# Attention sweep: where the G-context product is issued on the tensor engine, and the vector engine's per-tick schedule

A Trainium2 kernel in raw Bass, reviewed for correctness before it was run.

## The reference

~~~python
import numpy as np
import jax
import jax.numpy as jnp
def _softmax(x, axis=-1):
    return jax.nn.softmax(x, axis=axis)
def _gelu(x):
    return jax.nn.gelu(x, approximate=True)
def _silu(x):
    return jax.nn.silu(x)
def _sigmoid(x):
    return jax.nn.sigmoid(x)
def _layernorm(x, axis=-1, eps=1e-05):
    m = jnp.mean(x, axis=axis, keepdims=True)
    v = jnp.var(x, axis=axis, keepdims=True)
    return (x - m) / jnp.sqrt(v + eps)
def _scatter_add(tgt, idx, src, axis=0):
    return tgt.at[idx].add(src)
def _segment_sum(src, seg, n):
    return jax.ops.segment_sum(src, seg, n)
kernel_name = 'mk_xattn_ffn_d1_seqx_r4_d671fd'
def setup_inputs(seed: int=0):
    np.random.seed(seed)
    _w = jnp.asarray
    def _rec_inputs():
        import jax
        import jax.numpy as jnp
        _rk = jax.random.key(seed)
        x = -0.000125 + 0.9999 * jax.random.normal(jax.random.fold_in(_rk, 1), (64, 128, 512), jnp.float32)
        _lenS = 128 - jax.random.randint(jax.random.fold_in(_rk, 7), (64,), 0, max(1, 128 // 4) + 1, jnp.int32)
        _lenS2 = 128 - jax.random.randint(jax.random.fold_in(_rk, 8), (64,), 0, max(1, 128 // 4) + 1, jnp.int32)
        _ctx_2048P = jax.random.normal(jax.random.fold_in(_rk, 11), (64, 16, 512), jnp.float32)
        _ctx_2048c = jax.random.dirichlet(jax.random.fold_in(_rk, 511), 0.3 * jnp.ones((16,), jnp.float32), (64, 128))
        _ctx_2048t = jnp.einsum('bsk,bkd->bsd', _ctx_2048c, _ctx_2048P)
        _ctx_2048t = _ctx_2048t * jax.lax.rsqrt(jnp.mean(jnp.square(_ctx_2048t)) + 1e-12) * 0.953939
        ctx_2048 = -0.000514642 + 1.00011 * (_ctx_2048t + 0.3 * jax.random.normal(jax.random.fold_in(_rk, 611), (64, 128, 512), jnp.float32))
        _validS = jnp.arange(128)[None, :] < _lenS[:, None]
        _validS2 = jnp.arange(128)[None, :] < _lenS2[:, None]
        _causal = jnp.tril(jnp.ones((128, 128), dtype=bool))
        mask_BxS2_bk0 = jnp.logical_not(jnp.broadcast_to(_validS2[:, :], (64, 128)))
        return (x, ctx_2048, mask_BxS2_bk0)
    x, ctx_2048, mask_BxS2_bk0 = _rec_inputs()
    def _L0_xattn_setup():
        import jax, jax.numpy as jnp
        import numpy as np
        key = jax.random.key(seed)
        k1, k2, k3 = jax.random.split(key, 3)
        B, S, D, M = (8, 512, 512, 128)
        hidden_states = jax.random.normal(k1, (B, S, D), dtype=jnp.float32)
        memory_tokens = jax.random.normal(k2, (B, M, D), dtype=jnp.float32)
        memory_mask = jax.random.randint(k3, (B, M), 0, 2).astype(jnp.bool_)
        return {'hidden_states': hidden_states, 'memory_tokens': memory_tokens, 'memory_mask': memory_mask}
    _L0_xattn_all = _L0_xattn_setup()
    _L0_xattn_in = {k: v for k, v in _L0_xattn_all.items() if k in ()}
    del _L0_xattn_all
    def _L0_ffn_setup():
        import jax, jax.numpy as jnp
        import numpy as np
        B, S, H = (4, 512, 512)
        E = 8
        F = H // E
        TOPK = 2
        LORA_R = 16
        LORA_SCALE = 1.0
        key = jax.random.key(seed)
        ks = jax.random.split(key, 7)
        x = jax.random.normal(ks[0], (B, S, H), dtype=jnp.float32)
        G = jax.random.normal(ks[1], (H, E), dtype=jnp.float32)
        gate_w = jax.random.normal(ks[2], (E, F, H), dtype=jnp.float32) * np.float32(np.sqrt(2.0 / H))
        up_w = jax.random.normal(ks[3], (E, F, H), dtype=jnp.float32) * np.float32(np.sqrt(2.0 / H))
        down_w = jax.random.normal(ks[4], (E, H, F), dtype=jnp.float32) * np.float32(np.sqrt(2.0 / F))
        lora_A = jax.random.normal(ks[5], (E, LORA_R, H), dtype=jnp.float32) * np.float32(np.sqrt(2.0 / H))
        lora_B = jax.random.normal(ks[6], (E, H, LORA_R), dtype=jnp.float32) * np.float32(np.sqrt(2.0 / LORA_R))
        return {'x': x, 'G': G, 'gate_w': gate_w, 'up_w': up_w, 'down_w': down_w, 'lora_A': lora_A, 'lora_B': lora_B}
    _L0_ffn_all = _L0_ffn_setup()
    _L0_ffn_in = {k: v for k, v in _L0_ffn_all.items() if k in ('G', 'gate_w', 'up_w', 'down_w', 'lora_A', 'lora_B')}
    del _L0_ffn_all
    return {'x': x, 'ctx_2048': ctx_2048, 'mask_BxS2_bk0': mask_BxS2_bk0, 'L0_ffn_G': _L0_ffn_in['G'], 'L0_ffn_gate_w': _L0_ffn_in['gate_w'], 'L0_ffn_up_w': _L0_ffn_in['up_w'], 'L0_ffn_down_w': _L0_ffn_in['down_w'], 'L0_ffn_lora_A': _L0_ffn_in['lora_A'], 'L0_ffn_lora_B': _L0_ffn_in['lora_B']}
def reference(x, ctx_2048, mask_BxS2_bk0, L0_ffn_G, L0_ffn_gate_w, L0_ffn_up_w, L0_ffn_down_w, L0_ffn_lora_A, L0_ffn_lora_B):
    import jax
    import jax.numpy as jnp
    def _L0_xattn_ref(hidden_states, memory_tokens, memory_mask):
        import jax, jax.numpy as jnp
        import numpy as np
        B, S, D = hidden_states.shape
        scale = 1.0 / jnp.sqrt(jnp.asarray(D, hidden_states.dtype))
        scores = jnp.einsum('bsd,bmd->bsm', hidden_states, memory_tokens) * scale
        neg_inf = jnp.asarray(-1e+30, scores.dtype)
        scores = jnp.where(memory_mask[:, None, :], scores, neg_inf)
        attn = jax.nn.softmax(scores, axis=-1)
        readout = jnp.einsum('bsm,bmd->bsd', attn, memory_tokens)
        valid_b = jnp.any(memory_mask, axis=-1)
        out = jnp.where(valid_b[:, None, None], readout, jnp.zeros_like(readout))
        return out
    def _L0_ffn_ref(x, G, gate_w, up_w, down_w, lora_A, lora_B):
        import jax, jax.numpy as jnp
        import numpy as np
        B, S, H = (4, 512, 512)
        E = 8
        F = H // E
        TOPK = 2
        LORA_R = 16
        LORA_SCALE = 1.0
        scores = jax.nn.softmax(jnp.einsum('bsh,he->bse', x, G), axis=-1)
        value, indices = jax.lax.top_k(scores, TOPK)
        onehot = jax.nn.one_hot(indices, E, dtype=value.dtype)
        w = jnp.einsum('bsk,bske->bse', value, onehot)
        gate = jax.nn.silu(jnp.einsum('bsh,efh->bsef', x, gate_w))
        up = jnp.einsum('bsh,efh->bsef', x, up_w)
        gated = gate * up
        out = jnp.einsum('bsef,bse,ehf->bsh', gated, w, down_w)
        lr = jnp.einsum('bsh,erh->bser', x, lora_A)
        out = out + LORA_SCALE * jnp.einsum('bser,bse,ehr->bsh', lr, w, lora_B)
        return out
    x = x + _L0_xattn_ref(_layernorm(x, axis=-1), ctx_2048, mask_BxS2_bk0)
    x = x + _L0_ffn_ref(_layernorm(x, axis=-1), L0_ffn_G, L0_ffn_gate_w, L0_ffn_up_w, L0_ffn_down_w, L0_ffn_lora_A, L0_ffn_lora_B)
    return x
_drawn_inputs = setup_inputs
def setup_inputs(seed=0):
    import zlib
    import numpy as np
    out = dict(_drawn_inputs(seed))
    spreads = {}
    factors = {}
    for name, (base, spread) in spreads.items():
        noise = np.random.default_rng([zlib.crc32(name.encode()), seed]).standard_normal(out[name].shape)
        drawn = base * np.exp(spread * noise) if base else spread * noise
        out[name] = jnp.asarray(drawn.astype(out[name].dtype))
    for name, factor in factors.items():
        out[name] = (out[name] * factor).astype(out[name].dtype)
    return out
~~~

## The kernel before

This version passed the check below.

Parts that the change does not touch are left out, as marked.

~~~python
from contextlib import ExitStack
import numpy as np
import concourse.bass as bass
from concourse import mybir
F32 = mybir.dt.float32
F32R = mybir.dt.float32r
BF16 = mybir.dt.bfloat16
I32 = mybir.dt.int32
U32 = mybir.dt.uint32
U8 = mybir.dt.uint8
ALU = mybir.AluOpType
ACT = mybir.ActivationFunctionType
AX = mybir.AxisListType
B, S, D = 64, 128, 512
P = 128
KD = D // P
E, FE, R = 8, 64, 16
TOK = B * S
EPS = 1e-5
BIG = 1e30
SCALE = 1.0 / np.sqrt(float(D))
TB = 4
NB = B // TB
EP = E - 1
REGION = TOK + 2 * P
PADS = [REGION * e + P for e in range(EP)]
FIRST = [at + P for at in PADS]
NOWHERE = EP * REGION
ROWS = NOWHERE + P
XW, SHIFT, RSTD, W1, ROW1, W2, ROW2, TOKEN = 520, 512, 513, 514, 515, 516, 517, 518
ZW = D + XW
NQ = TOK // P + EP - 1
GU = 2 * FE + R
WE = KD * GU
Q = FE // 2
KG = 3 * Q
assert 2 * R == Q
BA = 11
KA = TB * BA - (EP - 1)
COVER = TB * BA + 2 * EP
KEPT = 64
GB, EB = 4, 3
assert E <= 1 << EB
GROUPS = [range(at, min(at + GB, hi)) for lo, hi in ((0, KA), (KA, NQ)) for at in range(lo, hi, GB)]
EARLY_GROUPS = -(-KA // GB)
assert COVER <= NQ
GP = 32
SEG = 3 * E
MR = 8
SPREAD_AT = {2: 12, 3: 20, 4: 27, 5: 36, 6: 44, 7: 51}
SWEEP = B + 2
WARM = 44, 12
SUMS_AT = sorted([*range(TB * 2 + 3, B, TB), B - 6, B - 2])
assert len(SUMS_AT) == 2 * E
TICKS = 2 * NQ + 3
TALLY, EARLY_TABLE = TB * BA + 4, TB * BA + 10
RANKED, SHARED, PACE, TABLE, SKIP = 1, 5, 3, 27, 34
RX, RC, RE = 11, 6, 16
assert RC % 2 == 0
CG, CT = D, D + E
CW = CT + KD * (S + E)
RO, RS = 9, 12
RI = RO + RS
IDENT, BEFORE, BASE, ROW0, LAST0, IOTA, NEXT, PART, SIGN, LOW, IDS, STRIPS, PACK = np.cumsum(
    [0, P, P, 2 * E, 2 * E, 2 * E, E, SEG, 1, 1, 1, TB, 2 * E]).tolist()
NCONST = PACK + len(GROUPS)
def xattn_moe(nc, x, cc, mask, wg, dn, dn_rest, g, consts, out):
    with ExitStack() as stack:
        def sb_of(held, name, shape, dt=F32):
            return held.enter_context(nc.sbuf_tensor(name, [P] + shape, dt))
        def sb(name, shape, dt=F32):
            return sb_of(stack, name, shape, dt)
        def sem(name):
            return stack.enter_context(nc.semaphore(name))
        def bank(name):
            return stack.enter_context(nc.psum_tensor(name, [P, 512], F32))
        bank0, bank1, bank2, bank3 = (bank(f"bank{i}") for i in range(4))
        rd_ps = [stack.enter_context(nc.psum_tensor(f"rd{i}", [P, 1024], F32)) for i in range(2)]
        RD, RG = 256, 768
        xT_ps, sc_ps, pT_ps, rt_ps = bank0, bank1, bank2, bank3
        GMEAN, TABLES, OVER, PROD, STRIP = 128, (64, 256), 448, 0, 128
# ... lines 82 to 100 left out
        Z = 16
# ... lines 102 to 135 left out
        mask_rows = nc.dram_tensor("mask_rows", (B, S), BF16).ap()
        x1_rows = nc.dram_tensor("x1_rows", (ROWS, XW), F32).ap()
        z_rows = nc.dram_tensor("z_rows", (ROWS, ZW), F32).ap()
# ... lines 139 to 173 left out
        MOMENTS = 6
# ... lines 175 to 185 left out
        def read_ahead(t):
            return {0: [], 1: [4, 5], 2: [6, 7], 3: [8, 9]}.get(t, [t + 6] if t + 6 < B else [])
        def in_sweep(t, stage):
            return 0 <= t - stage < B
        def blocks_of(i):
# ... lines 191 to 197 left out
        def _(sp):
# ... lines 199 to 214 left out
            load_cc(2)
            load_x(6)
            load_cc(3)
            load_x(7)
            load_x(8)
            load_cc(4)
            load_x(9)
            load_x(10)
            load_cc(5)
            for n in range(5, B):
                if n == 7:
                    sp.wait_ge(bias_ready, 2)
                    sp.dma_start(mask_rows[:], bias[0:B, 0:S]).then_inc(mask_kept, 16)
                for i in [i for i, at in SPREAD_AT.items() if at == n]:
                    sp.wait_ge(mask_kept, 16)
                    sp.dma_start(spread(i), bass.AP(tensor=mask_rows.tensor, offset=i * MR * S, ap=[[0, P], [1, MR * S]])).then_inc(mask_spread[i], 16)
                if n + 1 < B:
                    load_cc(n + 1)
                if n + 6 < B:
                    load_x(n + 6)
                if n % 6 == 1 and (n - 7) // 6 in range(E):
                    e = (n - 7) // 6
                    sp.dma_start(wg_sb[:, e, :], wg[:, e, :]).then_inc(wg_loaded, 16)
                if n % 6 == 4 and (n - 10) // 6 in range(E):
                    at = (PADS + [NOWHERE])[(n - 10) // 6]
                    if n == 10:
                        sp.wait_ge(pad_set, 2)
                    sp.dma_start(x1_rows[at:at + P, :], pad[:, D:ZW]).then_inc(padded[0], 16)
                if n + 6 in SUMS_AT:
                    i = SUMS_AT.index(n + 6)
                    if i % 2 == 0:
                        sp.dma_start(dn_part(i).bitcast(F32), dn[:, i // 2, :]).then_inc(dn_loaded, 16)
                    else:
                        sp.dma_start(dn_part(i)[KG:P, :].bitcast(F32), dn_rest[:, i // 2, :]).then_inc(dn_loaded, 16)
            def load_block(q):
                k, at = divmod(q, NQ)
                first = sp.value_load(first_row[KEPT:KEPT + 1, k, at:at + 1], min_val=0, max_val=ROWS - P)
                if q >= RI:
                    sp.wait_ge(row_left[q % RI], left(q, RI))
                if k == 0:
                    sp.dma_start(rows_of(q)[:, D:ZW], x1_rows[bass.ds(first, P), :]).then_inc(row_loaded[q % RI], 16)
                else:
                    sp.dma_start(rows_of(q), z_rows[bass.ds(first, P), :]).then_inc(row_loaded[q % RI], 16)
            def scattered(batches):
                for i in range(RE // TB):
                    sp.wait_ge(x1_scattered[i], all_left(batches, i, RE // TB) * TB)
            def blocks_left(n):
                for i in range(RI):
                    sp.wait_ge(row_left[i], all_left(n, i, RI))
            sp.wait_ge(tabT_ready, 1)
            sp.wait_ge(padded[0], 16 * E)
            scattered(BA)
            sp.wait_ge(masked_ready, 6 * MR)
            for q in range(2 * NQ):
                if q == RO:
                    for row in PADS + [NOWHERE]:
                        sp.dma_start(z_rows[row:row + P, :], pad[:]).then_inc(padded[1], 16)
                    sp.wait_ge(x1_ready, B)
                    sp.wait_ge(dn_ready, 2 * E)
                if q == KA:
                    sp.wait_ge(tabT_ready, 2)
                    scattered(NB)
                if q == NQ:
                    blocks_left(COVER)
                    sp.wait_ge(padded[1], 16 * E)
                if q == NQ + KA:
                    blocks_left(NQ)
                load_block(q)
            blocks_left(2 * NQ)
        @block.tensor
        def _(pe):
            def turn_x(n):
                pe.wait_ge(xn_ready, n + 1)
                if n >= 1:
                    pe.wait_ge(xnT_ready, n)
                for k in range(KD):
                    mm = pe.transpose(xT_ps[:, k * P:(k + 1) * P], xn[:, n % 2, k * P:(k + 1) * P], ident)
                mm.then_inc(xT_done, 1)
            def by_feature(n, k, width):
                at = CT + k * (S + E)
                return cc_sb[:, n % RC, at:at + width]
            def scores(n):
                pe.wait_ge(xnT_ready, n + 1)
                pe.wait_ge(cc_loaded[n % RC], 16 * (n // RC + 1))
                if n >= 1:
                    pe.wait_ge(masked_ready, n)
                    pe.wait_ge(part_ready, n)
                else:
                    pe.wait_ge(bias_ready, 2)
                    pe.wait_ge(before_ready, 1)
                if n < 2 * MR:
                    pe.matmul(sc_ps[:, 0:S + E], tile_of[:, n:n + 1].broadcast_to([P, S]), bias[:], start=True, stop=False)
                for k in range(KD):
                    if k == KD // 2 and n >= 1:
                        turn_prob(n - 1)
                        if n % 2 == 1:
                            context_by_g(n // 2)
                    mm = pe.matmul(sc_ps[:, 0:S + E], xnT[:, n % 2, k, :], by_feature(n, k, S + E), start=(n >= 2 * MR and k == 0), stop=(k == KD - 1))
                mm.then_inc(scores_done, 1)
            def strips_by_g(i):
                for n in (2 * i, 2 * i + 1):
                    pe.wait_ge(cc_loaded[n % RC], 16 * (n // RC + 1))
                if i == 0:
                    pe.wait_ge(g_centred, 2)
                else:
                    pe.wait_ge(x1_ready, 2 * i - 1)
                for k in range(0, KD, 2):
                    for j in range(4):
                        mm = pe.matmul(rd_ps[0][j * GP:(j + 1) * GP, STRIP:STRIP + S], g_strip[:, k + j % 2, :], by_feature(2 * i + j // 2, k + j % 2, S),
                                       start=(k == 0), stop=(k == KD - 2))
                mm.then_inc(strips_done, 1)
            def context_by_g(i):
                pe.wait_ge(strips_ready, i + 1)
                pe.matmul(rd_ps[0][:, PROD:PROD + 2 * E], g_parts[:], const_sb[:, STRIPS:STRIPS + 2 * E], start=True, stop=True).then_inc(prod_done, 1)
            def mean_g():
                pe.wait_ge(avg_set, 1)
                pe.wait_ge(g_loaded, 16)
                for k in range(KD):
                    mm = pe.matmul(pT_ps[:, GMEAN:GMEAN + E], avg, g_sb[:, k, :], start=(k == 0), stop=(k == KD - 1))
                mm.then_inc(mean_done, 1)
            def turn_prob(n):
                pe.wait_ge(prob_ready, n + 1)
                if n >= 1:
                    pe.wait_ge(pT_ready, n)
                pe.transpose(pT_ps[:, 0:S], prob[:, n % 2, :], ident).then_inc(pT_done, 1)
            def readout(n):
                pe.wait_ge(pT_ready, n + 1)
                pe.wait_ge(prod_ready, n // 2 + 1)
                if n >= 2:
                    pe.wait_ge(x1_ready, n - 1)
                pe.matmul(rd_ps[n % 2][:, RD:512], pT[:, n % 2, :], cc_sb[:, n % RC, 0:512 - RD], start=True, stop=True)
                pe.matmul(rd_ps[n % 2][:, 512:RG + E], pT[:, n % 2, :], cc_sb[:, n % RC, 512 - RD:CT], start=True, stop=True).then_inc(readout_done, 1)
            def add_rest(m):
                pe.wait_ge(place_ready, m + 1)
                if m == 0:
                    pe.wait_ge(after_set, 1)
                counted, chosen = rt_ps[:, 0:TB * 2 * E], hot[:, m % 2, :, :].rearrange("p b f -> p (b f)")
                mm = pe.matmul(counted, after[:], chosen, start=False, stop=False, skip_group_check=True)
                for ahead in range(1, TB):
                    mm = pe.matmul(counted[:, 0:(TB - ahead) * 2 * E], ones[:], chosen[:, ahead * 2 * E:], start=False, stop=(ahead == TB - 1), skip_group_check=True)
                return mm
            def rank(m):
                counted, chosen = rt_ps[:, 0:TB * 2 * E], hot[:, m % 2, :, :].rearrange("p b f -> p (b f)")
                pe.wait_ge(hot_ready, m + 1)
                if m == 0:
                    pe.wait_ge(before_ready, 3)
                    pe.matmul(counted, ones[:], base[:].rearrange("p (b f) -> p b f", b=1).broadcast_to([P, TB, 2 * E]), start=True, stop=False, skip_group_check=True)
                elif m == BA:
                    pe.wait_ge(tab_step, 1)
                else:
                    if m > BA:
                        pe.wait_ge(tabT_ready, 1)
                    add_rest(m - 1)
                mm = pe.matmul(counted, before[:], chosen, start=False, stop=False, skip_group_check=True)
                for back in range(1, TB):
                    mm = pe.matmul(counted[:, back * 2 * E:], ones[:], chosen[:, 0:(TB - back) * 2 * E], start=False, stop=(back == TB - 1), skip_group_check=True)
                mm.then_inc(count_done, 1)
            def total(m):
                add_rest(m - 1).then_inc(total_done, 1)
            def turn_table(i):
                (lo, hi), (first, last) = blocks_of(i), groups_of(i)
                pe.wait_ge(table_ready, 2 * i + 2)
                for k in range(4):
                    what = const_sb[:, PACK + first:PACK + last] if k < 2 else ident[:, lo:hi]
                    at = TABLES[i] + (k * (last - first) if k < 2 else 2 * (last - first) + (k - 2) * (hi - lo))
                    mm = pe.matmul(rt_ps[:, at:at + what.shape[1]], table[:, k:k + 1].broadcast_to([P, P]), what, start=False, stop=True, skip_group_check=True)
                mm.then_inc(tabT_done, 1)
            def warm_up(n):
                for _ in range(n):
                    pe.matmul(rd_ps[1][:, 512:512 + P], ones[:], ones[:], start=True, stop=True)
            pe.wait_ge(ones_set, 1)
            warm_up(WARM[0])
            pe.wait_ge(const_loaded, 16)
            pe.wait_ge(any_ready, 1)
            pe.matmul(rt_ps[:, 0:B], any_sb[0:B, :].broadcast_to([B, P]), ident[0:B, 0:B], start=True, stop=True).then_inc(valid_done, 1)
            warm_up(WARM[1])
            for t in range(SWEEP):
                if in_sweep(t, 1):
                    scores(t - 1)
                if t == 1:
                    mean_g()
                if t == B + 1:
                    turn_prob(B - 1)
                if in_sweep(t, 0):
                    turn_x(t)
                if in_sweep(t, 2):
                    readout(t - 2)
                if in_sweep(t, 1) and t % 2 == 1:
                    strips_by_g((t - 1) // 2)
                if in_sweep(t, 7) and (t - 7) % TB == 0:
                    rank((t - 7) // TB)
                if t == TALLY:
                    total(BA)
                if t == EARLY_TABLE:
                    pe.wait_ge(place_ready, BA + 1)
                    turn_table(0)
            def turn_h(q):
                if q < NQ:
                    pe.wait_ge(h_ready, q + 1)
                else:
                    pe.wait_ge(row_loaded[q % RI], 16 * (q // RI + 1))
                if q >= 2:
                    pe.wait_ge(hT_ready, q - 1)
                for k in range(KD):
                    mm = pe.transpose(hT_ps[q % 2][:, k * P:(k + 1) * P], rows_of(q)[:, k * P:(k + 1) * P], ident)
                mm.then_inc(hT_done, 1)
            word = {}
            def expert_at(q):
                k, at = divmod(q, NQ)
                g = next(i for i, group in enumerate(GROUPS) if at in group)
                if q == 0:
                    pe.wait_ge(tabT_ready, 1)
                if q == KA:
                    pe.wait_ge(tabT_ready, 2)
                if at == GROUPS[g].start:
                    word[0] = pe.value_load(packed[KEPT:KEPT + 1, k, g:g + 1], min_val=0, max_val=(1 << EB * GB) - 1)
                return pe.snap(word[0] // (1 << EB * (at - GROUPS[g].start)) % (1 << EB) * WE, min_val=0, max_val=(E - 1) * WE)
            def gate_up(q, at):
                pe.wait_ge(hT_ready, q + 1)
                if q >= 2:
                    pe.wait_ge(gg_ready, q - 1)
                for k in range(KD):
                    mm = pe.matmul(gu_ps[q % 2][:, 0:GU], hT[:, q % 2, k, :], wg_flat[:, bass.ds(at + k * GU, GU)], start=(k == 0), stop=(k == KD - 1))
                mm.then_inc(gu_done, 1)
            def turn_gated(q):
                pe.wait_ge(gg_ready, q + 1)
                if q >= 1:
                    pe.wait_ge(lo_ready, q)
                pe.transpose(gT_ps[0:KG, 0:P], gg[:, q % 2, :], ident).then_inc(ggT_done, 1)
            def down(q, at):
                j = q % 2
                pe.wait_ge(lo_ready, q + 1)
                pe.wait_ge(again, q + 1)
                if q >= 2:
                    pe.wait_ge(z_ready, q - 1)
                pe.matmul(y_ps[j][:], ggT_a[:, j, :], a_flat[:, bass.ds(at, D)], start=True, stop=False)
                pe.matmul(y_ps[j][:], ggT_b[:, j, :], b_flat[:, bass.ds(at, D)], start=False, stop=True).then_inc(y_done, 1)
            pe.wait_ge(wg_loaded, 16 * E)
            pe.wait_ge(dn_ready, 2 * E)
            experts = {0: expert_at(0)}
            for t in range(TICKS):
                turn, into, gated, back = (in_tick(t, i) for i in range(4))
                if t == 1:
                    pe.wait_ge(part_ready, B)
                if t == 2:
                    pe.wait_ge(x1_ready, B - 1)
                if t == 3:
                    pe.wait_ge(x1_ready, B)
                if turn is not None:
                    turn_h(turn)
                if into is not None:
                    gate_up(into, experts[into])
                if t + 1 < 2 * NQ:
                    experts[t + 1] = expert_at(t + 1)
                if gated is not None:
                    turn_gated(gated)
                if back is not None:
                    down(back, experts.pop(back))
                if t == RANKED:
                    rank(NB - 1)
                if t == SHARED:
                    total(NB)
                if t == TABLE:
                    turn_table(1)
                if t == SKIP:
                    pe.wait_ge(tab_step, 49)
                    pe.wait_ge(tabT_ready, 2)
                    pe.matmul(rt_ps[:, OVER:OVER + 2 * (COVER - KA)], ones[:], lanes[:].rearrange("p k q -> p (k q)"), start=False, stop=True, skip_group_check=True).then_inc(lanes_done, 1)
        @block.scalar
        def _(act):
            def keep_xT(n):
                act.wait_ge(xT_done, n + 1)
                if n >= 2:
                    act.wait_ge(scores_done, n - 1)
                act.copy(xnT[:, n % 2, :, :], xT_ps[:].rearrange("p (k s) -> p k s", k=KD)).then_inc(xnT_ready, 1)
            def keep_pT(n):
                act.wait_ge(pT_done, n + 1)
                if n >= 2:
                    act.wait_ge(readout_done, n - 1)
# ... lines 494 to 549 left out
            for t in range(SWEEP):
                if in_sweep(t, 2) and t % 2 == 0:
                    keep_strips((t - 2) // 2)
                if in_sweep(t, 2):
                    keep_pT(t - 2)
                if in_sweep(t, 2) and t % 2 == 0:
                    keep_prod((t - 2) // 2)
                if t + 2 in SUMS_AT:
                    down_hi(SUMS_AT.index(t + 2))
                if t in SUMS_AT:
# ... lines 560 to 562 left out
                    else:
                        down_same(i)
                if in_sweep(t, 0):
                    keep_xT(t)
                if in_sweep(t, 1):
                    softmax_exp(t - 1)
                if in_sweep(t, -1):
                    normalise_x(t + 1)
                if in_sweep(t, 8) and (t - 8) % TB == 0:
                    router_exp((t - 8) // TB)
            def normalise(q):
# ... lines 574 to 594 left out
            for t in range(TICKS):
# ... lines 596 to 604 left out
                if t == SHARED - 1:
                    router_exp(NB - 1)
        @block.vector
        def _(dve):
# ... lines 609 to 622 left out
            def kinds(j):
                return slice(0 if j + 1 < NB else 1, 2)
            def moment_sums(j):
                of = stats[:, j % 2, kinds(j), :, :]
                if j + 1 < NB:
                    dve.wait_ge(x_stats, TB * j)
                dve.wait_ge(x1_stats, TB * j)
                if j == 1:
                    dve.wait_ge(early_step, 5 * len(early))
                else:
                    dve.wait_ge(norm_step, 3 * (j - 1))
                    dve.wait_ge(x_norm_ready, 2 * min(j - 1, NB - 2))
                dve.tensor_tensor(apart[:, kinds(j), :], of[:, :, :, 1], of[:, :, :, 4], ALU.subtract).then_inc(moment, 1)
                dve.tensor_tensor(means[:, kinds(j), :], of[:, :, :, 1], of[:, :, :, 4], ALU.add).then_inc(moment, 1)
# ... lines 637 to 644 left out
            def moment_var(j):
                dve.wait_ge(moment, MOMENTS * (j - 1) + 5)
                dve.tensor_scalar(var[:, kinds(j), :], sums[:, kinds(j), :], 1.0 / D, EPS, ALU.mult, ALU.add).then_inc(moment, 1)
            def x_norm(m):
                dve.wait_ge(x_scale_ready, m - 1)
                dve.wait_ge(moment, MOMENTS * (m - 1))
# ... lines 651 to 758 left out
            EARLY, LATE = 4, 26
# ... lines 760 to 822 left out
                dve.wait_ge(tab_step, done)
                dve.tensor_tensor(jumps[:], jumps[:], row_at[:, :, 0], ALU.add).then_inc(tab_step, 1)
                dve.tensor_scalar(table[:, 0:2], expert[:], 1.0, None, ALU.mult).then_inc(table_ready, 1)
            def set_rows(done):
                dve.wait_ge(tab_step, done + 1)
                dve.tensor_scalar(table[:, 2:4], jumps[:], float(NOWHERE), None, ALU.min).then_inc(table_ready, 1)
            def overlap():
                for i in (1, 2):
                    dve.tensor_tensor(bounds[:, :, i * E:i * E + E], per_pass(ROW0, E), filled128[:], ALU.subtract).then_inc(tab_step, 1)
                dve.wait_ge(tab_step, 42)
                dve.tensor_tensor(jump[:], bounds[:, :, 1:], bounds[:, :, 0:SEG], ALU.subtract).then_inc(tab_step, 1)
                dve.wait_ge(tab_step, 43)
                dve.tensor_tensor(jump[:], jump[:], past[:], ALU.mult).then_inc(tab_step, 1)
                dve.wait_ge(tab_step, 44)
                dve.tensor_reduce(over[:], jump[:], AX.X, ALU.add).then_inc(tab_step, 1)
            def overlap_lanes():
                dve.wait_ge(tab_step, 45)
                dve.wait_ge(table_ready, 4)
                dve.tensor_tensor(over[:], over[:], table[:, 2:4], ALU.subtract).then_inc(tab_step, 1)
                dve.wait_ge(tab_step, 46)
                dve.tensor_scalar(over[:], over[:], 0.0, float(P), ALU.max, ALU.min).then_inc(tab_step, 1)
                dve.wait_ge(tab_step, 47)
                for k in range(2):
                    dve.tensor_scalar(lanes[:, k, :], ident[:, KA:COVER], over[:, k:k + 1], None, ALU.mult).then_inc(tab_step, 1)
            def keep_skip():
                dve.wait_ge(lanes_done, 1)
                dve.tensor_scalar(skip[:].rearrange("p k q -> p (k q)"), rt_ps[:, OVER:OVER + 2 * (COVER - KA)], q_here, float(ROWS),
                                  ALU.is_gt, ALU.mult).then_inc(skip_ready, 1)
            def keep_table(i):
                (lo, hi), (first, last) = blocks_of(i), groups_of(i)
                at = TABLES[i] + 2 * (last - first)
                dve.wait_ge(tabT_done, i + 1)
                dve.tensor_copy(packed[KEPT:KEPT + 1, :, first:last], rt_ps[KEPT:KEPT + 1, TABLES[i]:at].rearrange("p (k g) -> p k g", k=2))
                dve.tensor_copy(first_row[KEPT:KEPT + 1, :, lo:hi],
                                rt_ps[KEPT:KEPT + 1, at:at + 2 * (hi - lo)].rearrange("p (k q) -> p k q", k=2)).then_inc(tabT_ready, 1)
            dve.memset(zeros[:], 0.0)
            dve.memset(g_strip[:, :, E:GP], 0.0).then_inc(g_centred, 1)
            dve.memset(scan[0][:], 0.0).then_inc(tab_set, 1)
            dve.memset(scan[1][:], 0.0).then_inc(tab_set, 1)
            dve.memset(starts[:], float(NOWHERE)).then_inc(tab_set, 1)
            dve.memset(bounds[:], 0.0).then_inc(tab_set, 1)
            early_stats(0)
            early_mean(0)
            early_stats(1)
            early_mean(1)
            mask_rows()
            for n in (2, 3):
                early_stats(n)
                early_mean(n)
            for t in range(SWEEP):
                if in_sweep(t, 1):
                    mask_scores(t - 1)
                    keep_part(t - 1)
                j = t // TB if t % TB == 2 and t // TB in range(1, NB) else None
                if j is not None:
                    stats_x1(t - 3)
                if in_sweep(t, 3):
                    which_best(t - 3)
                if j is not None:
                    moment_sums(j)
                if in_sweep(t, 2):
                    row_weights(t - 2)
                if j is not None:
                    moment_square(j)
                if in_sweep(t, 6) and (t - 6) % TB == 0:
                    choose_pair((t - 6) // TB)
                if j is not None:
                    moment_add(j)
                if in_sweep(t, 8) and (t - 8) % TB == 0:
                    locate_place((t - 8) // TB)
                if in_sweep(t, 9) and (t - 9) % TB == 0:
                    weigh_inverse((t - 9) // TB)
                    number((t - 9) // TB)
                if in_sweep(t, 3) and j is None:
                    stats_x1(t - 3)
                if t == TALLY + 1:
                    early_counts()
                if t == TALLY + 2:
                    sum_step(EARLY, 0, E)
                if t == TALLY + 3:
                    place_blocks(EARLY + 3, E)
                if t == TALLY + 4:
                    jump_past(EARLY + 6, E)
                if t == TALLY + 5:
                    set_rows(EARLY + 11)
                if in_sweep(t, 6) and (t - 6) % TB == 0:
                    choose_hot((t - 6) // TB)
                if j is not None:
                    moment_var(j)
                if in_sweep(t, 8) and (t - 8) % TB == 0:
                    locate_row((t - 8) // TB)
                if in_sweep(t, 9) and (t - 9) % TB == 0:
                    weigh_row((t - 9) // TB)
                if t == 1:
                    centre_g()
                if t % TB == 3 and t // TB + 1 in range(2, NB):
                    x_norm(t // TB + 1)
                if t >= 3:
                    for n in read_ahead(t):
                        stats_x(n)
                else:
                    for n in read_ahead(t)[0:1]:
                        early_stats(n)
                if t == TALLY + 1:
                    early_filled()
                if t == TALLY + 2:
                    sum_step(EARLY, 1, E)
                if t == TALLY + 3:
                    place_starts(EARLY + 3, E)
                if t == TALLY + 4:
                    jump_sums(EARLY + 6, E)
                if in_sweep(t, 2):
                    add_readout(t - 2)
                if t == TALLY + 1:
                    early_scan()
                if t == TALLY + 2:
                    sum_step(EARLY, 2, E)
                if t == TALLY + 3:
                    jump_blocks(EARLY + 6, E)
                if t == TALLY + 4:
                    set_table(EARLY + 11)
                if t < 3:
                    for n in read_ahead(t)[0:1]:
                        early_mean(n)
                    for n in read_ahead(t)[1:]:
                        early_stats(n)
                        early_mean(n)
                if t == 1:
                    dve.wait_ge(tab_set, 4)
                    dve.wait_ge(const_loaded, 16)
                    dve.tensor_copy(starts[:, :, 0:E], per_pass(ROW0, E)).then_inc(tab_set, 1)
                if in_sweep(t, 2):
                    best(t - 2)
                if in_sweep(t, 8) and (t - 8) % TB == 0:
                    weigh_sum((t - 8) // TB)
                if t == EARLY_TABLE:
                    keep_table(0)
            which_best(B - 1)
            stats_x1(B - 1)
            choose_pair(NB - 1)
            moment_sums(NB)
            choose_hot(NB - 1)
            moment_square(NB)
            moment_add(NB)
            moment_var(NB)
            def twice(rows):
                return bass.AP(tensor=rows.tensor, offset=rows.offset, ap=[list(rows.ap[0]), [Q, 2], [1, Q + R]])
            def halves(rows):
                return rows.rearrange("p (i c) -> p i c", c=Q)
            def gated(q):
                j = q % 2
                dve.wait_ge(th_ready, q + 1)
                if q >= 2:
                    dve.wait_ge(gg_ready, q - 1)
                dve.scalar_tensor_tensor(out=halves(t1[:, j, :])[:, 0:3:2, :], in0=halves(th[:, j, :]), scalar=1.0, in1=halves(gu_ps[j][:, 0:FE]),
                                         op0=ALU.add, op1=ALU.mult).then_inc(t1_ready, 1)
                dve.wait_ge(t1_ready, q + 1)
                if q >= 2:
                    dve.wait_ge(ggT_done, q - 1)
                dve.tensor_tensor(gg[:, j, :].rearrange("p (i c) -> p i c", i=2), t1[:, j, :].rearrange("p (i c) -> p i c", i=2),
                                  twice(gu_ps[j][:, FE:GU]), ALU.mult).then_inc(gg_ready, 1)
            def gated_lo(q):
                dve.wait_ge(hi_ready, q + 1)
                if q >= 2:
                    dve.wait_ge(y_done, q - 1)
                dve.tensor_tensor(ggT_b[0:KG, q % 2, :], gT_ps[0:KG, 0:P], ggT_a[0:KG, q % 2, :].bitcast(F32), ALU.subtract).then_inc(lo_ready, 1)
            def gated_again(q):
                dve.tensor_copy(ggT_a[KG:P, q % 2, :], ggT_a[0:Q, q % 2, :].bitcast(F32))
                dve.tensor_copy(ggT_b[KG:P, q % 2, :], ggT_a[2 * Q:KG, q % 2, :].bitcast(F32)).then_inc(again, 1)
            def add_expert(q):
                (k, at), row = divmod(q, NQ), rows_of(q)
                weight, to = D + (W1, W2)[k], D + (ROW2, TOKEN)[k]
                dve.wait_ge(y_done, q + 1)
                if KA <= at < COVER:
                    dve.wait_ge(skip_ready, 1)
                    place_at = row[:, to:to + 1].bitcast(I32)
                    dve.tensor_tensor(place_at, place_at, skip[:, k, at - KA:at - KA + 1], ALU.add)
                dve.scalar_tensor_tensor(out=row[:, D:2 * D], in0=y_ps[q % 2][:], scalar=row[:, weight:weight + 1], in1=row[:, D:2 * D],
                                         op0=ALU.mult, op1=ALU.add).then_inc(z_ready, 1)
            dve.memset(t1[:, :, Q:2 * Q], 2.0)
            for t in range(TICKS):
                into, part, back = (in_tick(t, i) for i in (1, 2, 3))
                if into is not None:
                    gated(into)
                if part is not None:
                    gated_lo(part)
                    gated_again(part)
                if back is not None:
                    add_expert(back)
                if t == RANKED + 1:
                    locate_place(NB - 1)
                    locate_row(NB - 1)
                if t == SHARED:
                    weigh_sum(NB - 1)
                    number(NB - 1)
                    weigh_inverse(NB - 1)
                    weigh_row(NB - 1)
                if t == SHARED + PACE:
                    late_counts()
# ... lines 1022 to 1044 left out
        def _(pool):
# ... lines 1046 to 1122 left out
            for t in range(SWEEP):
                if in_sweep(t, 10):
                    pool.wait_ge(x1_ready, min(t - 2, B))
                    scatter_x1(t - 10)
                if t % TB == 2 and t // TB + 1 in range(2, NB):
                    x_scale(t // TB + 1)
                if in_sweep(t, 6) and (t - 6) % TB == 0:
                    norms((t - 6) // TB)
                if in_sweep(t, 7) and (t - 7) % TB == 0:
                    gaps((t - 7) // TB)
                    turn_gaps((t - 7) // TB)
                if t in SUMS_AT:
                    down_parts(SUMS_AT.index(t))
            for n in range(SWEEP - 10, B - TB):
                scatter_x1(n)
            norms(NB - 1)
            gaps(NB - 1)
            turn_gaps(NB - 1)
            for q in range(2 * NQ):
                scatter_block(q)
                if q % 3 == 2 and q // 3 in range(TB):
                    scatter_x1(B - TB + q // 3)
def kernel(x, ctx_2048, mask_BxS2_bk0, L0_ffn_G, L0_ffn_gate_w, L0_ffn_up_w, L0_ffn_down_w, L0_ffn_lora_A, L0_ffn_lora_B):
# ... lines 1146 to 1166 left out
    consts[:, NEXT:NEXT + SEG] = np.tile(np.append(np.ones(E - 1), 1 - E), 3)
# ... lines 1168 to 1180 left out
    args = [nc.dram_tensor(n, a.shape, mybir.dt.from_np(a.dtype), kind="ExternalInput").ap() for n, a in arrays.items()]
    args.append(nc.dram_tensor("out_x", (TOK, D), F32, kind="ExternalOutput").ap())
# ... lines 1183 to 1185 left out
~~~

## The change

The change takes the small matmul that forms the context's product with G out of the middle of the score accumulation. It is issued as its own step of the same tick, after the scores and before the next transpose of x, so the four score matmuls are interrupted only by the probability transpose. The vector engine's sweep tick is also shortened by taking the x-normalisation step out of its per-tick list. The arithmetic of the attention, router and expert passes is meant to stay as it was.

~~~diff
--- before.py
+++ after.py
@@ -306,10 +306,8 @@
                     pe.matmul(sc_ps[:, 0:S + E], tile_of[:, n:n + 1].broadcast_to([P, S]), bias[:], start=True, stop=False)
                 for k in range(KD):
                     if k == KD // 2 and n >= 1:
                         turn_prob(n - 1)
-                        if n % 2 == 1:
-                            context_by_g(n // 2)
                     mm = pe.matmul(sc_ps[:, 0:S + E], xnT[:, n % 2, k, :], by_feature(n, k, S + E), start=(n >= 2 * MR and k == 0), stop=(k == KD - 1))
                 mm.then_inc(scores_done, 1)
             def strips_by_g(i):
                 for n in (2 * i, 2 * i + 1):
@@ -394,8 +392,10 @@
                 if t == 1:
                     mean_g()
                 if t == B + 1:
                     turn_prob(B - 1)
+                if in_sweep(t, 2) and t % 2 == 0:
+                    context_by_g((t - 2) // 2)
                 if in_sweep(t, 0):
                     turn_x(t)
                 if in_sweep(t, 2):
                     readout(t - 2)
@@ -914,10 +914,8 @@
                 if in_sweep(t, 9) and (t - 9) % TB == 0:
                     weigh_row((t - 9) // TB)
                 if t == 1:
                     centre_g()
-                if t % TB == 3 and t // TB + 1 in range(2, NB):
-                    x_norm(t // TB + 1)
                 if t >= 3:
                     for n in read_ahead(t):
                         stats_x(n)
                 else:
~~~

## The check

The check is the build for the chip, then a run in the instruction-level simulator with its race detector on. The run must end, and the outputs must be finite and agree with the reference within bounds. The ways it can end:

A. it passes
B. a data race: two accesses to the same memory (SBUF, PSUM or DRAM) that nothing orders, a PSUM bank conflict among them
C. a semaphore race: a wait that different increments can meet, or an increment or clear that is not ordered with a wait and can change what the wait sees
D. deadlock or hang: instructions wait on each other for ever, whether the build finds the cycle, the simulator stops, or the run times out
E. NaN or inf turns up in an output or on the way
F. wrong values: finite, but they differ from the reference by more than the check allows
G. a read of memory that was never written or still holds another tile's data, or an access out of bounds
H. the build refuses the kernel: no space, an operand or instruction that the hardware rules do not allow, or a check of the builder such as low-precision accumulation
I. the chip stops the program with an error

## The review, before the run

**1. Vector-engine sweep: `x_norm` (least trusted)**

The diff deletes `if t % TB == 3 and t // TB + 1 in range(2, NB): x_norm(t // TB + 1)` and no hunk adds a call elsewhere. The hunk offsets (-2, +2, then 914 to 914) confirm that no other line was added. In the visible sweep and tail this was the only call, so `x_norm` is now defined and apparently never issued.

The question is who still depends on it. `moment_sums(j)` for j ≥ 2 waits with `dve.wait_ge(x_norm_ready, 2 * min(j - 1, NB - 2))`. With NB = 16, the old call ran for m = 2..15, which is 14 calls. The largest wait is 2·14 = 28, so the protocol fits two increments per `x_norm` call. The body of `x_norm` is left out, but the name, the factor 2 and the cap NB − 2 all point to it as the only producer.

Tracing the ticks:
- Before: `x_norm(2)` ran at t = 7 and `moment_sums(2)` at t = 8 waited for 2.
- After: t = 4 runs `moment_sums(1)`, which takes the `early_step` branch and passes.
- At t = 8, j = 2. The engine issues `mask_scores(7)`, `keep_part(7)`, `stats_x1(5)` and `which_best(5)`, then reaches `moment_sums(2)` and waits for `x_norm_ready >= 2`. The count is 0.

The wait sits in the vector engine's own in-order stream and nothing later on another engine supplies the count. `row_weights(6)`, `add_readout(6)` and everything behind them never issue. `x1_ready` stays at 6, and the tensor engine, Pool and the store queue run dry behind it.

The scalar engine's `normalise_x(8)`, at its tick 7, should also need the statistics that `x_norm` turns into the shift. If it waits on the same semaphore, `xn_ready` stops at 8 and `turn_x(8)` blocks too. If it did not wait, stale values would be used, but the vector engine would still stop at t = 8, long before any output is complete.

**2. Tensor engine: `context_by_g` moved**

- Trip count: formerly odd n = 1..63 gave i = 0..31 inside `scores(2i+1)`, at tick 2i+2. Now even t = 2..64 gives i = 0..31 at the same tick. The 32 `prod_done` increments are unchanged.
- No cycle: the product waits for `strips_ready >= i+1`, from `keep_strips`, first in the scalar engine's tick. `scores(t-1)`, now wholly ahead of it, needs `xnT_ready`, `masked_ready`, `part_ready` and `prob_ready`, all from tick t−1. Nothing there needs `keep_prod` of tick t.
- It is still ahead of `readout(t-2)`, which waits for `prod_ready >= n//2+1`. The chain strips, product, readout is kept.
- PSUM: it writes `rd_ps[0][:, 0:16]` with `start=True`. The strips at columns 128..255 of that bank have been read by then (`strips_ready`). The old readout there was drained by `strips_by_g`'s wait for `x1_ready >= 2i-1`. `readout` starts only after `prod_ready`. No new collision.
- The score group is in `bank1`, and the Trainium skill's "PSUM — Partial Sum Buffer" page limits a start's bit clearing to the written bank and quadrants. Neither the old nor the new position disturbs the score sum.
- `g_parts` reuse: the scalar engine passes `keep_prod(i)` before it can reach `keep_strips(i+1)`, so the product has read its operand.

**3. Other matters**

Pool's `x_scale` calls at t % 4 == 2 are untouched and still post `x_scale_ready`, but their visible consumer is gone. Shapes, dtypes, operands and allocations do not change, so the build has nothing new to refuse. The expert passes are unchanged but are not reached.

A pass would require another producer of `x_norm_ready` inside an omitted helper. That conflicts with the exact 14 × 2 match.

Chances: A 2%, B 1%, C 1%, D 93%, E 0.5%, F 1%, G 1%, H 0.3%, I 0.2%.

Forecast: D

## The result

The version deadlocked.

~~~text
DeadlockException: Deadlock detected!
simulate(): machine quiescent with 9 timeline(s) still parked — deadlock:
  core 0 I-101: parked on SemWait { wait: SyncWait { sync_type: semaphore, id: 158, ant_name: Some("readout_done"), wait_mode: sem_ge_imm, wait_value: Some(7), wait_reg: None }, receive_overhead_ns: 0 }
  core 0 I-12164: parked on SemWait { wait: SyncWait { sync_type: semaphore, id: 145, ant_name: Some("x_norm_ready"), wait_mode: sem_ge_imm, wait_value: Some(2), wait_reg: None }, receive_overhead_ns: 4 }
  core 0 I-14774: parked on SemWait { wait: SyncWait { sync_type: semaphore, id: 158, ant_name: Some("readout_done"), wait_mode: sem_ge_imm, wait_value: Some(7), wait_reg: None }, receive_overhead_ns: 11 }
  core 0 I-18519: parked on SemWait { wait: SyncWait { sync_type: semaphore, id: 159, ant_name: Some("x1_ready"), wait_mode: sem_ge_imm, wait_value: Some(8), wait_reg: None }, receive_overhead_ns: 8 }
  core 0 I-2796: parked on DeviceAcquire { device: Engine { engine: PE, component: WAIT_STAGE }, role: OTHER, parts: DeviceParts { mask: 65535, mode: 0 } }
  core 0 I-2796: parked on SemWait { wait: SyncWait { sync_type: semaphore, id: 165, ant_name: Some("strips_ready"), wait_mode: sem_ge_imm, wait_value: Some(4), wait_reg: None }, receive_overhead_ns: 29 }
  core 0 I-2798: parked on DeviceAcquire { device: Engine { engine: PE, component: WAIT_STAGE }, role: OTHER, parts: DeviceParts { mask: 65535, mode: 0 } }
  Core 0: ACT is stuck at I-12164 (EventSemaphore, just before kernel.py:512): x_norm_ready (Sem145) is 0 and must be >= 2. Nothing found on this core adds to it.
  Core 0: PL is stuck at I-18519 (EventSemaphore, just before kernel.py:1094): x1_ready (Sem159) is 6 and must be >= 8. DVE I-14775 (TensorScalarPtr, kernel.py:688) would add 1, but comes 1 instruction after I-14774, where DVE is stuck; 57 more instructions would add to it.
  Core 0: DVE is stuck at I-14774 (EventSemaphore, just before kernel.py:688): readout_done (Sem158) is 6 and must be >= 7. PE I-2807 (Matmult, kernel.py:344) would add 1, but comes 8 instructions after I-2796, where PE is stuck; 57 more instructions would add to it.
  Core 0: SP is stuck at I-101 (DMACopy, kernel.py:206): readout_done (Sem158) is 6 and must be >= 7. PE I-2807 (Matmult, kernel.py:344) would add 1, but comes 8 instructions after I-2796, where PE is stuck; 57 more instructions would add to it.
[cut]
~~~

## The repair

A later version passed the same check. Against the failing version:

~~~diff
--- before.py
+++ after.py
@@ -945,18 +945,20 @@
                     for n in read_ahead(t)[1:]:
                         early_stats(n)
                         early_mean(n)
                 if t == 1:
                     dve.wait_ge(tab_set, 4)
                     dve.wait_ge(const_loaded, 16)
                     dve.tensor_copy(starts[:, :, 0:E], per_pass(ROW0, E)).then_inc(tab_set, 1)
                 if in_sweep(t, 2):
                     best(t - 2)
+                if t % TB == 2 and t // TB + 1 in range(2, NB):
+                    x_norm(t // TB + 1)
                 if in_sweep(t, 8) and (t - 8) % TB == 0:
                     weigh_sum((t - 8) // TB)
                 if t == EARLY_TABLE:
                     keep_table(0)
             which_best(B - 1)
             stats_x1(B - 1)
             choose_pair(NB - 1)
             moment_sums(NB)
             choose_hot(NB - 1)
~~~

## Why

**The fault.** The change deletes these two lines from the vector engine's sweep and puts the call nowhere else:

`if t % TB == 3 and t // TB + 1 in range(2, NB):`
`x_norm(t // TB + 1)`

With TB = 4 and NB = 16 they ran at t = 7, 11, …, 59, for m = 2..15, which is 14 calls. `moment_sums` waits for `2 * min(j - 1, NB - 2)`, at most 28, so two increments per call fit. After the change `x_norm` is never called. The tool confirms that no other producer exists: `x_norm_ready (Sem145) is 0 and must be >= 2. Nothing found on this core adds to it.`

**Order of events.**
- ACT is the root. Its tick 7 ends, in code order, with `keep_xT(7)`, `softmax_exp(6)`, `normalise_x(8)`. `keep_strips(3)` opens tick 8.
- PE is parked on `strips_ready` >= 4, which is `context_by_g(3)` at its t = 8. PE has therefore passed `scores(7)`, which needed `keep_xT(7)`. ACT's stop lies after `keep_xT(7)` and before the strips of tick 8. That fits `normalise_x(8)`, the first x not covered by the early statistics (n = 0..7).
- PE's order at t = 8 is `scores(7)`, `context_by_g(3)`, `turn_x(8)`, `readout(6)`. It waits at the second for ACT's `keep_strips(3)`, which stands behind ACT's stop. So `readout(6)` never issues and `readout_done` stays at 6.
- DVE at its t = 8 reaches `add_readout(6)` and needs `readout_done` >= 7, so `x1_ready` stays at 6.
- Pool needs `x1_ready` >= 8, which matches `pool.wait_ge(x1_ready, min(t - 2, B))` at t = 10. SP needs `readout_done` >= 7 before a load.

This is no cycle. It is a chain that ends at a wait nobody can satisfy. DVE's own wait on `x_norm_ready`, in `moment_sums(2)` at t = 10, was not reached.

**The repair.** Two added lines call `x_norm(t // TB + 1)` at `t % TB == 2`, after `best(t - 2)`. That gives t = 6, 10, …, 58 and again m = 2..15, so all 14 calls return. The call stands after `moment_var(j)` of the same tick, and `x_norm` itself waits for `moment` and `x_scale_ready`. At t = 6 the first call precedes `moment_sums(2)` at t = 10 in DVE order and supplies ACT's `normalise_x(8)`. The missing producer is restored, so this is a cure and not a silencing.

Moving the call from remainder 3 to remainder 2 is not needed to supply the increments. Restoring the deleted lines at their old place should also do it, but that is not run together with the moved `context_by_g`.

The tensor-engine hunks did not cause the fault. The repair leaves them alone and passes. In the old position `context_by_g(3)` would have waited for the same strips, and `turn_x(8)` behind it waits for `normalise_x(8)` in any case.

**Not settled.** The body of `normalise_x`, and that of `x_norm` after its first two waits, are left out. Two increments per call, and line 512 belonging to `normalise_x`, are inferred from counts and order. The tool's list is also cut.

## On a chip

Yes: the scalar engine would wait for ever on a semaphore that no instruction raises, and the run would end in a timeout. This rests on the code and on the Trainium skill, "Debugging Trainium Hangs", which gives unsatisfiable semaphore waits as a cause of kernel hangs; no chip run is shown.

## The review in hindsight

The forecast was right, and the step that decided it was sound: no other hunk adds a call to `x_norm`, and 14 calls of two increments match the largest wait of 28 exactly.

The route to the stop was wrong. The review wrote "At t = 8, j = 2" and "t = 4 runs `moment_sums(1)`". The code sets `j = t // TB if t % TB == 2`, so j = 1 falls at t = 6 and j = 2 at t = 10, while t = 8 gives no j. DVE therefore did not stop at `moment_sums(2)`. It stopped at `add_readout(6)`, as a consequence. `row_weights(6)`, said never to issue, stands before that stop in code order.

The actual root was the branch left conditional: "If it waits on the same semaphore, `xn_ready` stops at 8 and `turn_x(8)` blocks too." PE then stopped one step earlier, at `context_by_g(3)`, which the changed code places ahead of `turn_x`. The value `x1_ready` = 6 came out right, since DVE did stop within its t = 8, though at another wait than the one named.

## What to carry to other kernels

When a change removes or moves a call that raises a semaphore, list every wait on that semaphore on all engines and count the increments that remain. A wait with no producer parks its engine for good and starves every engine downstream. Evaluate each tick condition with numbers before naming where an engine stops. In a deadlock report, look first for the semaphore to which nothing adds; the other parked engines may only be its consequences.
